# A change to a kernel

A Trainium2 kernel in Tile for eight cores. Each change is traced through the code before it is run; then its result is given, and at the end why.

## The inputs

From the reference program:

~~~python
kernel_name = 'mk_recurrent_d1_jaxref_r8_dbb3de'
_drawn_inputs = setup_float32
def setup_float32(seed: int=0):
    np.random.seed(seed)
    _w = jnp.asarray
    def _L0_attn_setup():
        import jax, jax.numpy as jnp
        import numpy as np
        D_MODEL, NUM_HEADS, D_HEAD, SEQ, BATCH = (128, 16, 64, 512, 1)
        key = jax.random.key(0)
        ks = jax.random.split(key, 5)
        scale = 1.0 / np.sqrt(D_MODEL)
        x = jax.random.normal(ks[0], (BATCH, SEQ, D_MODEL), dtype=jnp.float32)
        W_K = jax.random.normal(ks[1], (NUM_HEADS, D_HEAD, D_MODEL), dtype=jnp.float32) * scale
        W_Q = jax.random.normal(ks[2], (NUM_HEADS, D_HEAD, D_MODEL), dtype=jnp.float32) * scale
        W_V = jax.random.normal(ks[3], (NUM_HEADS, D_HEAD, D_MODEL), dtype=jnp.float32) * scale
        W_O = jax.random.normal(ks[4], (D_MODEL, NUM_HEADS * D_HEAD), dtype=jnp.float32) * scale
        return {'x': x, 'W_K': W_K, 'W_Q': W_Q, 'W_V': W_V, 'W_O': W_O}
    _L0_attn_in = _L0_attn_setup()
    def _L0_ffn_setup():
        import jax, jax.numpy as jnp
        import numpy as np
        HIDDEN = 128
        INTER = 512
        key = jax.random.key(0)
        k1, k2, k3, k4, k5 = jax.random.split(key, 5)
        hidden_states = jax.random.normal(k1, (4, 256, HIDDEN), dtype=jnp.float32)
        W1 = jax.random.normal(k2, (HIDDEN, INTER), dtype=jnp.float32) * (1.0 / np.sqrt(HIDDEN))
        b1 = jax.random.normal(k3, (INTER,), dtype=jnp.float32) * 0.02
        W2 = jax.random.normal(k4, (INTER, HIDDEN), dtype=jnp.float32) * (1.0 / np.sqrt(INTER))
        b2 = jax.random.normal(k5, (HIDDEN,), dtype=jnp.float32) * 0.02
        return {'hidden_states': hidden_states, 'W1': W1, 'b1': b1, 'W2': W2, 'b2': b2}
    _L0_ffn_in = _L0_ffn_setup()
    _d = {'L0_attn_x': _L0_attn_in['x'], 'L0_attn_W_K': _L0_attn_in['W_K'], 'L0_attn_W_Q': _L0_attn_in['W_Q'], 'L0_attn_W_V': _L0_attn_in['W_V'], 'L0_attn_W_O': _L0_attn_in['W_O'], 'L0_ffn_W1': _L0_ffn_in['W1'], 'L0_ffn_b1': _L0_ffn_in['b1'], 'L0_ffn_W2': _L0_ffn_in['W2'], 'L0_ffn_b2': _L0_ffn_in['b2']}
    _x0 = _d['L0_attn_x']
    _d['L0_attn_x'] = jax.random.normal(jax.random.fold_in(jax.random.key(0), 1), (4, 1024, 128), dtype=_x0.dtype)
    del _x0
    return _d
def setup_float32(seed=0):
    import zlib
    import numpy as np
    out = dict(_drawn_inputs(seed))
    spreads = {}
    factors = {'L0_ffn_b1': 8.0, 'L0_ffn_b2': 8.0}
    for name, (base, spread) in spreads.items():
        noise = np.random.default_rng([zlib.crc32(name.encode()), seed]).standard_normal(out[name].shape)
        drawn = base * np.exp(spread * noise) if base else spread * noise
        out[name] = jnp.asarray(drawn.astype(out[name].dtype))
    for name, factor in factors.items():
        out[name] = (out[name] * factor).astype(out[name].dtype)
    return out
def setup_inputs():
    return {k: jnp.asarray(v).astype(jnp.bfloat16) for k, v in setup_float32(0).items()}
~~~

## The kernel

This version passes the check below.

~~~python
import contextlib
import concourse.bass as bass
from concourse import mybir
from concourse.masks import make_identity
BF = mybir.dt.bfloat16
F32 = mybir.dt.float32
ACTF = mybir.ActivationFunctionType
ALU = mybir.AluOpType
ET = mybir.EngineType
ORDER = """
du du du du du du du bn.0.0 bn.0.1 ag.0.1 ag.0.0 ga.0.1 gae.0.1 wt0@z pw.0.1 wk0e gb.0.1 bn.1.1 bn.2.0 bn.1.0
ag.2.0 bn.2.1 ag.1.1 wq0e ag.1.0 ag.2.1 bn.3.1 ga.1.4 nmv.0.0 bn.3.0 gsq.0.0 du wvt@s wv0t ag.3.1 pw.1.2 wkt
nmv.0.1 ag.3.0 xt.0@z pw.2.4 nmv.1.0 nmv.1.1 gae.1.4 xt.1@z wv0e gb.1.4 wved wked xa.0 nmv.2.1 nmp.2.0 xa.1
gc.0.1 gsq.1.1 gsq.1.2 gce.0.1 kp.0.0@z nmp.3.1 ke.0.0 vp.3.0@z vp.2.0 vp.1.0 v0.1@s gsq.1.3 vq.2.0 gc.1.4@z
gce.1.4 vea.1 vqa.3.0 wqt@s wqe sc.0 v0.0 xt.2@z vqa.1.0 kp.1.0@z kp.2.0 kp.3.0@s xe.2 gw0 ex.0 vea.0 ka.3.0
ke.1.0 kp.0.1@z sc.1 ex.1 kp.1.1@z ke.2.0 sc.2 ke.0.1 ke.1.1 kp.2.1 sc.5 nmp.3.0 mk.0 xt.3 ex.2 zo.0.0 ke.2.1
xe.3 gok ex.5 av.0.1 sc.4 v0.2@z ve.2 mk.1 kp.3.1 av.0.0 xnhp sc.3 rd.0.0 zs.0.0 ke.3.1 mk.2 ex.4 kp.1.2 ex.3
sc.8 mk.3 vp.3.1@z ke.1.2 vq.3.1 sc.6 kp.0.2@z ke.0.2 ex.8 sc.9 ex.6 hp.0 zo.1.0 sc.10 ex.9 hp.1 xhp av.1.0 sc.7
ex.10 he.0 he.1 zo.2.0 kp.2.2 av.1.1 sc.12 ex.7 kp.3.2 av.2.0 sc.13 av.2.1 mk.8 mk.4 mk.10 ke.2.2 rd.1.0 zs.1.0
ke.3.2 ex.12 vp.2.1 sc.11 ex.13 rd.2.0 vp.1.1 zo.3.0 zs.2.0 zo.0.1 av.3.1 av.3.0 vq.2.1 sc.15 rd.3.0 vq.1.1
ex.11 ex.15 zs.3.0 av.4.0 av.5.1 sc.14 hp.3 hp.2 ex.14 zo.2.1 he.3 av.8.0 av.4.1 sc.19 mk.12 mk.6 he.2 sc.16
av.5.0 ex.19 ex.16 rd.0.1 av.9.1 av.8.1 av.9.0 rd.2.1 yp.1 zt.0.2.4 zs.0.1 zs.2.1 zo.1.1 sc.18 zo.3.1 sc.17
av.7.1 av.6.1 av.11.1 av.6.0 th.1 ge.1 ze.0.2.4 av.7.0 ex.18 ex.17 rd.1.1 av.11.0 kp.0.3 wot av.10.1 sc.21 ex.21
zs.1.1 sc.22 zo.0.2 av.10.0 av.12.0 av.14.1 av.13.1 ke.0.3 rd.3.1 woed zs.3.1 ex.22 kp.1.3 sc.20 zo.1.2 av.12.1
av.13.0 yp.0 ex.20 mk.15 mk.21 sc.23 sc.24 ke.1.3 mk.18 th.0 ge.0 ex.23 av.16.1 av.14.0 av.16.0 gs rd.0.2
av.17.0 av.15.0 zs.0.2 av.17.1 av.15.1 ex.24 v0.3 rd.1.2 zs.1.2 zt.0.0.2 zo.3.2 sc.27 sc.28 ex.27 av.22.0 zo.2.2
av.23.0 ex.28 ve.3 ze.0.0.2 av.19.0 kp.2.3 ke.2.3 zt.1.0.2 av.20.0 av.21.1 ze.1.0.2 av.23.1 sc.26 ex.26 mk.24
sc.25 gt zt.1.2.4 av.20.1 kp.3.3 av.18.0 sc.31 av.19.1 av.21.0 ex.25 av.22.1 ze.1.2.4 ke.3.3 av.18.1 rd.2.2
rd.3.2 zs.3.2 zs.2.2 sc.29 op.0 ex.31 op.1 ex.29 sc.30 sc.32 zo.0.3 ex.30 sg.0 zo.1.3 av.27.0 av.26.0 av.24.0
av.26.1 zt.2.0.2 av.27.1 sg.1 mk.28 mig.0 sd.0 ex.32 sc.33 zt.2.2.4 av.24.1 av.28.1 av.25.1 av.25.0 av.29.1
sc.35 ex.33 mig.1 mk.32 sc.37 ze.2.0.2 ze.2.2.4 rd.0.3 sd.1 zs.0.3 ex.35 zo.2.3 av.30.1 av.31.1 op.2 av.30.0
fi.0 sg.2 ex.37 av.32.1 sc.34 av.28.0 av.29.0 sc.36 ex.34 av.33.1 av.32.0 av.35.1 av.31.0 ex.36 sc.38 av.33.0
av.35.0 av.34.0 fi.1 av.34.1 mi.2 rd.1.3 zs.1.3 sc.39 sd.2 mk.36 zot.0 ex.38 eh.39.0 avt.37.1.0 zt.3.0.2
avt.37.0.0 avt.36.1.0 avt.38.1.0 eh.39.1 rd.2.3 zs.2.3 avt.38.0.0 zot.1 avt.36.0.1 avt.36.0.0 avt.39.1.0
avt.39.0.0 avt.36.1.1 zea.3.0.2 avt.37.0.1 avt.37.1.1 avt.38.1.1 zt.3.2.3@s zea.3.2.3 avt.39.0.1 cm rdt.0
avt.38.0.1 avt.39.1.1 zst.0 rdt.1 ztt.0 zet.0 oat.0@z zst.1 obt.0 ztt.1 oat.1 sgt.0 zet.1 obt.1 mit.0 cl sdt.0
sgt.1 mit.1 sdt.1 fi.2 fit.0 fit.1
"""
def input_shard_spec():
    return {
        "L0_attn_x": (("core_a", "core_b"), None, None),
        "L0_attn_W_K": ("hbm", None, None),
        "L0_attn_W_Q": ("hbm", None, None),
        "L0_attn_W_V": ("hbm", None, None),
        "L0_attn_W_O": (None, "hbm"),
    }
def kernel(tc, ins, outs):
    nc = tc.nc
    x, out = ins["L0_attn_x"], outs[0]
    psum = bass.MemoryType.PSUM
    with (
        contextlib.ExitStack() as ctx,
        tc.tile_pool(name="const", bufs=1) as cp,
        tc.tile_pool(name="work", bufs=2) as wp,
        tc.tile_pool(name="pt", bufs=14) as ptp,
        tc.tile_pool(name="ps_s", bufs=2, space=psum) as ps_s,
        tc.tile_pool(name="ps_z", bufs=2, space=psum) as ps_z,
        tc.tile_pool(name="ps_m", bufs=2, space=psum) as ps_m,
        tc.manual_schedule(engines={ET.PE, ET.Activation, ET.DVE, ET.Pool}),
    ):
        every = [cp.tile([128, 8, 256], BF, name=f"every{jj}") for jj in range(4)]
        minet = [cp.tile([128, 256], BF, name=f"mine{jj}") for jj in range(4)]
        evh = [cp.tile([128, 8, 128 + 4 * t], BF, name=f"evh{t}") for t in range(2)]
        mih = [cp.tile([128, 128 + 4 * t], BF, name=f"mih{t}") for t in range(2)]
        geve = cp.tile([128, 8, 512], BF, name="geve")
        pid = nc.gpsimd.partition_id()
        cc = ctx.enter_context(
            tc.collective(replica_groups=[list(range(8))], shared_outs=[e[:] for e in every[:3] + evh] + [geve[:]], sems=6)
        )
        xs = cp.tile([128, 4, 2, 128], BF, name="xs")
        xv = x[0].rearrange("(j p t) d -> p j t d", p=128, t=2)
        wq = cp.tile([128, 4, 128], BF, name="wq")
        wk = cp.tile([128, 4, 128], BF, name="wk")
        wv = cp.tile([128, 4, 128], BF, name="wv")
        wo = cp.tile([128, 4, 128], BF, name="wo")
        w1 = cp.tile([128, 4, 128], BF, name="w1")
        w2 = cp.tile([128, 4, 128], BF, name="w2")
        b1 = cp.tile([128, 4], BF, name="b1")
        b2 = cp.tile([128, 128], BF, name="b2")
        def wview(name):
            return ins[name][:, :, :].rearrange("n h d -> (n h) d").rearrange("(c p) d -> p c d", p=128)
        wkv, wqv, wvv = wview("L0_attn_W_K"), wview("L0_attn_W_Q"), wview("L0_attn_W_V")
        nc.sync.dma_start(out=xs[:, 0], in_=xv[:, 0])
        nc.sync.dma_start(out=xs[:, 1:4], in_=xv[:, 1:4])
        nc.sync.dma_start(out=wk[:, 0], in_=wkv[:, 0])
        nc.sync.dma_start(out=wq[:, 0], in_=wqv[:, 0])
        nc.sync.dma_start(out=wk[:, 1:4], in_=wkv[:, 1:4])
        nc.sync.dma_start(out=wq[:, 1:4], in_=wqv[:, 1:4])
        nc.sync.dma_start(out=wv[:], in_=wvv)
        nc.sync.dma_start(out=w1[:], in_=ins["L0_ffn_W1"][:, :].rearrange("h (c i) -> h c i", c=4))
        with nc.allow_non_contiguous_dma("small bias loads"):
            nc.sync.dma_start(out=b1[:], in_=ins["L0_ffn_b1"][:].rearrange("(c i) -> i c", c=4))
            nc.sync.dma_start(out=b2[:], in_=ins["L0_ffn_b2"][:].partition_broadcast(128))
        nc.sync.dma_start(out=w2[:], in_=ins["L0_ffn_W2"][:, :].rearrange("(c i) h -> i c h", c=4))
        nc.sync.dma_start(out=wo[:], in_=ins["L0_attn_W_O"][:, :].rearrange("d (c f) -> d c f", c=4))
        nc.scalar.preload_act_table_set("exp_and_others")
        wz = cp.tile([128, 512], BF, name="wz")
        nc.vector.memset(wz[:], 0.0)
        ident = cp.tile([128, 128], BF, name="ident")
        make_identity(nc, ident[:])
        va = cp.tile([128, 8, 8, 65], BF, name="va")
        nc.vector.memset(va[:, :, :, 64:65], 1.0)
        mv = cp.tile([128, 4, 2, 2], F32, name="mv")
        vpe = cp.tile([128, 4, 2], F32, name="vpe")
        cst = cp.tile([128, 3, 4, 2], F32, name="cst")
        nc.vector.memset(cst[:, 0], 1e-5)
        nc.vector.memset(cst[:, 1], -0.5)
        nc.vector.memset(cst[:, 2], -1.0)
        rstd = cp.tile([128, 4, 2], F32, name="rstd")
        xn = cp.tile([128, 4, 2, 128], BF, name="xn")
        xh = cp.tile([128, 4, 2, 128], F32, name="xh")
        N = {}
        def node(f):
            N[f.__name__.strip("_")] = f
            return f
        sts = {}
        nbt = cp.tile([128, 4, 2], F32, name="nbt")
        @node
        def bn(j, t):
            st = wp.tile([128, 6], F32, name="st", bufs=8)
            nc.vector.bn_stats(out=st[:], in_=xs[:, j, t])
            sts[j, t] = st
        @node
        def ag(j, t):
            nc.vector.bn_aggr(out=mv[:, j, t], in_=sts[j, t][:])
        @node
        def pw(a, b):
            nc.gpsimd.tensor_tensor(out=vpe[:, a:b], in0=mv[:, a:b, :, 1], in1=cst[:, 0, a:b], op=ALU.add)
            nc.gpsimd.tensor_tensor(out=rstd[:, a:b], in0=vpe[:, a:b], in1=cst[:, 1, a:b], op=ALU.pow)
        def norm(eng, j, t):
            eng.tensor_scalar(
                out=xn[:, j, t], in0=xs[:, j, t], scalar1=mv[:, j, t, 0:1], scalar2=rstd[:, j, t : t + 1],
                op0=ALU.subtract, op1=ALU.mult,
            )
        @node
        def nmv(j, t):
            norm(nc.vector, j, t)
        @node
        def nmp(j, t):
            norm(nc.gpsimd, j, t)
        wkT = cp.tile([128, 4, 128], BF, name="wkT")
        wqT = cp.tile([128, 4, 128], BF, name="wqT")
        wvT = cp.tile([128, 4, 128], BF, name="wvT")
        woT = cp.tile([128, 4, 128], BF, name="woT")
        gate = cp.tile([128, 4], F32, name="gate")
        gate8 = cp.tile([128, 1], F32, name="gate8")
        ps = {}
        pools = {"m": ps_m, "z": ps_z, "s": ps_s}
        sel = ["m"]
        def pm(shape, dtype, name):
            return pools[sel[0]].tile(shape, dtype, name=name, tag=sel[0])
        def trans(key, srcs):
            p = pm([128, len(srcs), 128], BF, name="tp")
            ps[key] = p
            for i, a in enumerate(srcs):
                nc.tensor.transpose(p[:, i], a, ident[:])
        @node
        def wt0():
            trans("wt0", [wk[:, 0], wq[:, 0]])
        @node
        def wk0e():
            nc.scalar.copy(wkT[:, 0:1], ps["wt0"][:, 0:1])
        @node
        def wq0e():
            nc.scalar.copy(wqT[:, 0:1], ps["wt0"][:, 1:2])
        @node
        def gw0():
            nc.vector.tensor_scalar(out=wqT[:, 0], in0=wqT[:, 0], scalar1=gate[:, 0:1], scalar2=None, op0=ALU.mult)
        @node
        def wkt():
            trans("wkt", [wk[:, c] for c in range(1, 4)])
        @node
        def wke():
            nc.scalar.copy(wkT[:, 1:4], ps["wkt"][:])
        @node
        def wqt():
            trans("wqt", [wq[:, c] for c in range(1, 4)])
        @node
        def wqe():
            nc.vector.tensor_tensor(
                out=wqT[:, 1:4], in0=ps["wqt"][:], in1=gate[:, 1:4].unsqueeze(2).to_broadcast([128, 3, 128]), op=ALU.mult
            )
        @node
        def wv0t():
            trans("wv0", [wv[:, 0]])
        @node
        def wv0e():
            nc.scalar.copy(wvT[:, 0:1], ps["wv0"][:])
        @node
        def wvt():
            trans("wvt", [wv[:, c] for c in range(1, 4)])
        @node
        def wve():
            nc.scalar.copy(wvT[:, 1:4], ps["wvt"][:])
        @node
        def wot():
            trans("wot", [wo[:, c] for c in range(4)])
        @node
        def woe():
            nc.scalar.activation(woT[:], ps["wot"][:], ACTF.Copy, scale=0.5)
        xnT = cp.tile([128, 1024], BF, name="xnT")
        kq = cp.tile([128, 4, 2, 1024], BF, name="kq")
        @node
        def xt(jj):
            trans(("xt", jj), [xn[:, jj, t] for t in range(2)])
        @node
        def xe(jj):
            nc.vector.tensor_copy(
                xnT[:, jj * 256 : jj * 256 + 256].rearrange("d (p t) -> d t p", t=2), ps["xt", jj][:]
            )
        @node
        def kp(c, jj):
            p = pm([128, 2, 256], F32, name="kqp")
            ps["kp", c, jj] = p
            cols = slice(jj * 256, jj * 256 + 256)
            for k, w in enumerate((wkT, wqT)):
                nc.tensor.matmul(p[:, k], w[:, c], xnT[:, cols], start=(k == 0), stop=(k == 1), skip_group_check=True)
        @node
        def ke(c, jj):
            nc.vector.tensor_copy(kq[:, c, :, jj * 256 : jj * 256 + 256], ps["kp", c, jj][:])
        @node
        def xa(jj):
            nc.scalar.copy(xnT[:, jj * 256 : jj * 256 + 256].rearrange("d (p t) -> d t p", t=2), ps["xt", jj][:])
        @node
        def vea(jj):
            nc.scalar.copy(
                va[:, 2 * jj : 2 * jj + 2, 0:2, 0:64], ps["v0", jj][:].rearrange("p t (h e) -> p t h e", h=2)
            )
        @node
        def vqa(c, half):
            nc.scalar.copy(
                va[:, 4 * half : 4 * half + 4, 2 * c : 2 * c + 2, 0:64],
                ps["vp", c, half][:].rearrange("p k (h e) -> p k h e", h=2),
            )
        @node
        def zea(jj, a, b):
            nc.scalar.copy(zta[:, a:b, jj], ps["zt", jj, a][:].rearrange("p (c t) q -> p c (t q)", t=2))
        @node
        def hea(k):
            nc.scalar.activation(hT[:, k], ps["hp", k][:], ACTF.Relu, bias=b1[:, k : k + 1])
        @node
        def wked():
            nc.vector.tensor_copy(wkT[:, 1:4], ps["wkt"][:])
        @node
        def wved():
            nc.vector.tensor_copy(wvT[:, 1:4], ps["wvt"][:])
        @node
        def wv0ed():
            nc.vector.tensor_copy(wvT[:, 0:1], ps["wv0"][:])
        @node
        def woed():
            nc.vector.tensor_scalar(out=woT[:], in0=ps["wot"][:], scalar1=0.5, scalar2=None, op0=ALU.mult)
        @node
        def nb(j):
            nc.vector.scalar_tensor_tensor(
                out=nbt[:, j], in0=mv[:, j, :, 0], scalar=-1.0, in1=rstd[:, j], op0=ALU.mult, op1=ALU.mult
            )
        @node
        def nma(j, t):
            nc.scalar.activation(
                xn[:, j, t], xs[:, j, t], ACTF.Identity, bias=nbt[:, j, t : t + 1], scale=rstd[:, j, t : t + 1]
            )
        @node
        def ka(c, jj):
            nc.scalar.copy(kq[:, c, :, jj * 256 : jj * 256 + 256], ps["kp", c, jj][:])
        @node
        def v0(jj):
            p = pm([128, 2, 128], F32, name="v0p")
            ps["v0", jj] = p
            for t in range(2):
                kt = 2 * jj + t
                nc.tensor.matmul(
                    p[:, t], xnT[:, kt * 128 : kt * 128 + 128], wvT[:, 0],
                    start=(t == 0), stop=(t == 1), skip_group_check=True,
                )
        @node
        def ve(jj):
            nc.vector.tensor_copy(
                va[:, 2 * jj : 2 * jj + 2, 0:2, 0:64], ps["v0", jj][:].rearrange("p t (h e) -> p t h e", h=2)
            )
        @node
        def vp(c, half):
            p = pm([128, 4, 128], F32, name="vp")
            ps["vp", c, half] = p
            for i in range(4):
                kt = 4 * half + i
                nc.tensor.matmul(
                    p[:, i], xnT[:, kt * 128 : kt * 128 + 128], wvT[:, c],
                    start=(i == 0), stop=(i == 3), skip_group_check=True,
                )
        @node
        def vq(c, half):
            nc.vector.tensor_copy(
                va[:, 4 * half : 4 * half + 4, 2 * c : 2 * c + 2, 0:64],
                ps["vp", c, half][:].rearrange("p k (h e) -> p k h e", h=2),
            )
        avg = cp.tile([128, 128], BF, name="avg")
        nc.vector.memset(avg[:], 1.0 / 128.0)
        xnh = cp.tile([128, 512], BF, name="xnh")
        hT = cp.tile([128, 4, 512], BF, name="hT")
        gm = cp.tile([128, 512], BF, name="gm")
        g = cp.tile([128, 2, 512], BF, name="g")
        @node
        def xnhp():
            nc.gpsimd.tensor_copy(out=xnh[:], in_=xnT[:, bass.ds((pid % 2) * 512, 512)])
        @node
        def xhp():
            nc.gpsimd.tensor_scalar(out=xh[:], in0=xs[:], scalar1=0.5, scalar2=0.0, op0=ALU.mult, op1=ALU.add)
        @node
        def hp(k):
            p = pm([128, 512], F32, name="hp")
            ps["hp", k] = p
            nc.tensor.matmul(p[:], w1[:, k], xnh[:], start=True, stop=True)
        @node
        def he(k):
            nc.vector.tensor_scalar(
                out=hT[:, k], in0=ps["hp", k][:], scalar1=b1[:, k : k + 1], scalar2=0.0, op0=ALU.add, op1=ALU.max
            )
        @node
        def yp(jl):
            p = pm([128, 2, 128], F32, name="yp")
            ps["yp", jl] = p
            nc.tensor.matmul(
                p[:], avg[:], b2[:].unsqueeze(1).to_broadcast([128, 2, 128]), start=True, stop=False, skip_group_check=True
            )
            for t in range(2):
                for k in range(4):
                    hv = hT[:, k, jl * 256 : jl * 256 + 256].rearrange("i (p t) -> i t p", t=2)
                    nc.tensor.matmul(
                        p[:, t], hv[:, t], w2[:, k], start=False, stop=(t == 1 and k == 3), skip_group_check=True
                    )
        @node
        def th(jl):
            t = wp.tile([128, 2, 128], F32, name="th")
            ps["th", jl] = t
            nc.scalar.activation(t[:], ps["yp", jl][:], ACTF.Tanh, scale=0.5)
        @node
        def ge(jl):
            nc.vector.scalar_tensor_tensor(
                out=gm[:, jl * 256 : jl * 256 + 256].rearrange("p (t d) -> p t d", t=2), in0=ps["th", jl][:], scalar=1.0,
                in1=ps["yp", jl][:], op0=ALU.add, op1=ALU.mult,
            )
        @node
        def gs():
            inc = cc.remote_dma_broadcast_einops(geve[:], gm[:], remote_sem=cc.sems[4], repeat="R p f -> S p R f")
            cc.wait_inc(cc.sems[4], inc, acquire=[geve[:]])
        @node
        def gt():
            nc.gpsimd.tensor_copy(out=g[:], in_=geve[:, bass.ds((pid // 2) * 2, 2), :])
        units = []
        for jj in range(4):
            for c in range(4):
                units.append((jj, c, [2 * jj, 2 * jj + 1], True))
                for k in range(0, 2 * jj, 2):
                    units.append((jj, c, [k, k + 1], False))
        n = len(units)
        LD, LU = n - 4, n - 1
        pts = {}
        one = cp.tile([128, 128], BF, name="one")
        nc.vector.memset(one[:], 1.0)
        onef = cp.tile([128, 128], F32, name="onef")
        nc.vector.memset(onef[:], 1.0)
        @node
        def sc(u):
            jj, c, kts, diag = units[u]
            p = ps_s.tile([128, 2, 512], F32, name="sp", tag="s")
            ps["sc", u] = p
            for i, kt in enumerate(kts):
                q0 = 128 if (diag and i == 1) else 0
                w = 256 - q0
                o = i * 256
                if u == LD:
                    o = 0 if i else 128
                for hh in range(2):
                    rows = slice(hh * 64, hh * 64 + 64)
                    nc.tensor.matmul(
                        p[:, hh, o : o + w],
                        kq[rows, c, 0, kt * 128 : kt * 128 + 128],
                        kq[rows, c, 1, jj * 256 + q0 : jj * 256 + 256],
                        start=(i == 0), stop=(i == 1), skip_group_check=True,
                    )
        @node
        def ex(u):
            pt = ptp.tile([128, 2, 512], BF, name="pt")
            w = 384 if units[u][3] else 512
            o = 128 if u == LD else 0
            nc.scalar.activation(
                pt[:, :, o : o + w], ps["sc", u][:, :, 0:w], ACTF.Exp, scale=gate8[:, 0:1] if u == 0 else 0.125
            )
            pts[u] = pt
        @node
        def eh(u, t):
            if t == 0:
                pts[u] = ptp.tile([128, 2, 512], BF, name="pt")
            nc.scalar.activation(
                pts[u][:].rearrange("p h (t i q) -> p h t i q", t=2, i=2)[:, :, t],
                ps["sc", u][:].rearrange("p h (i q t) -> p h t i q", t=2, i=2)[:, :, t], ACTF.Exp, scale=0.125,
            )
        @node
        def mk(u):
            pt = pts[u]
            if u == LD:
                nc.gpsimd.memset(pt[:, :, 0:128], 0.0)
                v = pt[:, :, 128:384].rearrange("p h (s q) -> p h s q", s=2)
            else:
                v = pt[:].rearrange("p h (s q) -> p h s q", s=2)[:, :, :, 0:128]
            nc.gpsimd.affine_select(
                out=v, in_=v, pattern=[[0, 2], [0, 2], [1, 128]], compare_op=ALU.is_ge, fill=0.0,
                base=0, channel_multiplier=-1,
            )
        cur = {}
        rden = cp.tile([128, 4, 4, 2, 2], F32, name="rden")
        zsb = {c: cp.tile([128, 4, 2, 2, 64], BF, name=f"zs{c}") for c in range(4)}
        zta = cp.tile([128, 4, 4, 256], BF, name="zta")
        ok = cp.tile([128, 64], F32, name="ok")
        gok = cp.tile([128, 1], F32, name="gok")
        okm = cp.tile([128, 1], F32, name="okm")
        def check(o, r, seed, res):
            nc.vector.tensor_scalar(out=o, in0=r, scalar1=1e-30, scalar2=seed, op0=ALU.is_ge, op1=ALU.mult)
            nc.vector.scalar_tensor_tensor(out=o, in0=r, scalar=1e30, in1=o, op0=ALU.is_le, op1=ALU.mult)
            nc.vector.tensor_reduce(out=res, in_=o, op=ALU.min, axis=mybir.AxisListType.X)
        @node
        def cm():
            r = rden[:].rearrange("p c j t h -> p (c j t h)")
            check(ok[:, 0:60], r[:, 0:60], gok[:], okm[:])
        @node
        def cl():
            r = rden[:].rearrange("p c j t h -> p (c j t h)")
            nc.vector.tensor_scalar(
                out=mih[1][:, 128:132], in0=r[:, 60:64], scalar1=okm[:], scalar2=None, op0=ALU.mult
            )
        ga = cp.tile([128, 2, 4, 128], BF, name="ga")
        gq = cp.tile([128, 4], F32, name="gq")
        @node
        def ga_(a, b):
            p = ps_s.tile([128, 2, 512], F32, name="gap", tag="s")
            ps["ga", a] = p
            for c in range(a, b):
                for hh in range(2):
                    rows = slice(hh * 64, hh * 64 + 64)
                    nc.tensor.matmul(
                        p[:, hh, (c - a) * 128 : (c - a) * 128 + 128], wq[rows, c], wk[rows, c],
                        start=(c == a), stop=(c == b - 1), skip_group_check=True,
                    )
        @node
        def gae(a, b):
            nc.scalar.copy(
                ga[:, :, a:b], ps["ga", a][:, :, 0 : (b - a) * 128].rearrange("p h (c e) -> p h c e", e=128)
            )
        @node
        def gb(a, b):
            p = ps_s.tile([128, 2, 512], F32, name="gbp", tag="s")
            ps["gb", a] = p
            for c in range(a, b):
                for hh in range(2):
                    nc.tensor.matmul(
                        p[:, hh, (c - a) * 128 : (c - a) * 128 + 128], ga[:, hh, c], ga[:, hh, c],
                        start=(c == a), stop=(c == b - 1), skip_group_check=True,
                    )
        @node
        def gsq(a, c):
            junk = wp.tile([128, 2, 128], F32, name="gjunk")
            nc.scalar.activation(
                junk[:], ps["gb", a][:, :, (c - a) * 128 : (c - a) * 128 + 128], ACTF.Square, accum_out=gq[:, c : c + 1]
            )
        @node
        def gc(a, b):
            p = pm([128, 4], F32, name="gcp")
            ps["gc", a] = p
            nc.tensor.matmul(p[:, a:b], onef[:], gq[:, a:b], start=True, stop=True)
        @node
        def gce(a, b):
            if a == 0:
                nc.vector.tensor_scalar(
                    out=gate8[:], in0=ps["gc", a][:, 0:1], scalar1=400.0, scalar2=0.125, op0=ALU.is_le, op1=ALU.mult
                )
            nc.vector.tensor_scalar(
                out=gate[:, a:b], in0=ps["gc", a][:, a:b], scalar1=400.0, scalar2=None, op0=ALU.is_le
            )
        @node
        def gok_():
            nc.vector.tensor_reduce(out=gok[:], in_=gate[:], op=ALU.min, axis=mybir.AxisListType.X)
        left = {(c, jj): 2 * jj + 2 for c in range(4) for jj in range(4)}
        lefth = [8, 8]
        begun = set()
        @node
        def zo(c, jj):
            ps["z", c, jj] = ps_z.tile([128, 2, 2, 65], F32, name="zp", tag="z")
        @node
        def zot(t):
            ps["zt", t] = ps_z.tile([128, 2, 65], F32, name="zp", tag="z")
        @node
        def av(u, i):
            jj, c, kts, diag = units[u]
            z = ps["z", c, jj]
            left[c, jj] -= 1
            last = left[c, jj] == 0
            st = (c, jj) not in begun
            begun.add((c, jj))
            pt = pts[u]
            kt = kts[i]
            for hh in range(2):
                for t in range(2):
                    if diag and i == 1:
                        if t == 0:
                            continue
                        lhs = pt[:, hh, 256:384]
                    else:
                        lhs = pt[:, hh, i * 256 + t * 128 : i * 256 + t * 128 + 128]
                    nc.tensor.matmul(
                        z[:, t, hh], lhs, va[:, kt, 2 * c + hh], start=st, stop=last, skip_group_check=True
                    )
                    st = False
        @node
        def avt(u, i, t):
            jj, c, kts, diag = units[u]
            z = ps["zt", t]
            lefth[t] -= 1
            start, stop = t not in begun, lefth[t] == 0
            begun.add(t)
            for hh in range(2):
                if u == LU:
                    lhs = pts[u][:].rearrange("p h (t i q) -> p h t i q", t=2, i=2)[:, hh, t, i]
                else:
                    o = 256 * i if u != LD else 256 - 256 * i
                    lhs = pts[u][:, hh, o : o + 256].rearrange("p (q t) -> p t q", t=2)[:, t]
                nc.tensor.matmul(
                    z[:, hh], lhs, va[:, kts[i], 2 * c + hh], start=bool(start and hh == 0),
                    stop=bool(stop and hh == 1), skip_group_check=True,
                )
        @node
        def rdt(t):
            nc.vector.reciprocal(rden[:, 3, 3, t], ps["zt", t][:, :, 64])
        @node
        def zst(t):
            nc.vector.tensor_tensor(
                out=zsb[3][:, 3, t], in0=ps["zt", t][:, :, 0:64],
                in1=rden[:, 3, 3, t].unsqueeze(2).to_broadcast([128, 2, 64]), op=ALU.mult,
            )
        zth = [cp.tile([128, 128], BF, name=f"zth{t}") for t in range(2)]
        @node
        def ztt(t):
            trans(("ztt", t), [zsb[3][:, 3, t].rearrange("p h e -> p (h e)")])
        @node
        def zet(t):
            nc.vector.tensor_copy(zth[t][:], ps["ztt", t][:, 0])
        @node
        def oat(t):
            p = pm([128, 128], F32, name="op")
            ps["ot", t] = p
            for c in range(3):
                zv = zta[:, c, 3].rearrange("f (p t) -> f t p", t=2)
                nc.tensor.matmul(p[:], zv[:, t], woT[:, c], start=(c == 0), stop=False, skip_group_check=True)
        @node
        def obt(t):
            nc.tensor.matmul(ps["ot", t][:], zth[t][:], woT[:, 3], start=False, stop=True, skip_group_check=True)
        @node
        def sgt(t):
            s = wp.tile([128, 128], F32, name="sgt")
            ps["sgt", t] = s
            nc.vector.tensor_tensor(
                out=s[:], in0=ps["ot", t][:], in1=g[:, 1, 256 + t * 128 : 384 + t * 128], op=ALU.mult
            )
        @node
        def mit(t):
            nc.vector.tensor_tensor(out=mih[t][:, 0:128], in0=ps["sgt", t][:], in1=xh[:, 3, t], op=ALU.add)
        @node
        def mig(jj):
            nc.gpsimd.tensor_tensor(
                out=minet[jj][:, 0:256].rearrange("p (t d) -> p t d", t=2), in0=ps["sg", jj][:], in1=xh[:, jj], op=ALU.add
            )
        @node
        def sdt(t):
            sem = sems[3] if t == 0 else sems[5]
            inc = cc.remote_dma_broadcast_einops(evh[t][:], mih[t][:], remote_sem=sem, repeat="R p f -> S p R f")
            cc.wait_inc(sem, inc, acquire=[evh[t][:]])
        ob3 = cp.tile([128, 4, 256], BF, name="ob3")
        @node
        def fit(t):
            ev = evh[t][:, :, 0:128].rearrange("p (b h) f -> p b h f", h=2)
            ov = out[:, 768:1024, :].rearrange("b (p t) d -> p b (t d)", t=2)
            for b in (slice(0, 2), slice(2, 4)) if t else (slice(0, 4),):
                nc.vector.tensor_tensor(
                    out=ob3[:, b, t * 128 : t * 128 + 128], in0=ev[:, b, 0], in1=ev[:, b, 1], op=ALU.add
                )
                if t:
                    nc.sync.dma_start(out=ov[:, b], in_=ob3[:, b])
        @node
        def rd(c, jj):
            nc.vector.reciprocal(rden[:, c, jj], ps["z", c, jj][:, :, :, 64])
        @node
        def zs(c, jj):
            nc.vector.tensor_tensor(
                out=zsb[c][:, jj], in0=ps["z", c, jj][:, :, :, 0:64],
                in1=rden[:, c, jj].unsqueeze(3).to_broadcast([128, 2, 2, 64]), op=ALU.mult,
            )
        @node
        def zt(jj, a, b):
            trans(
                ("zt", jj, a),
                [zsb[c][:, jj, t].rearrange("p h e -> p (h e)") for c in range(a, b) for t in range(2)],
            )
        @node
        def ze(jj, a, b):
            nc.vector.tensor_copy(zta[:, a:b, jj], ps["zt", jj, a][:].rearrange("p (c t) q -> p c (t q)", t=2))
        sems = list(cc.sems)
        ops = {}
        @node
        def op(jj):
            p = pm([128, 2, 128], F32, name="op")
            ps["o", jj] = p
            for c in range(4):
                zv = zta[:, c, jj].rearrange("f (p t) -> f t p", t=2)
                for t in range(2):
                    nc.tensor.matmul(
                        p[:, t], zv[:, t], woT[:, c], start=(c == 0 and t == 0), stop=(c == 3 and t == 1),
                        skip_group_check=True,
                    )
        @node
        def sg(jj):
            t = wp.tile([128, 2, 128], F32, name="sg")
            ps["sg", jj] = t
            nc.vector.tensor_tensor(
                out=t[:], in0=ps["o", jj][:],
                in1=g[:, jj // 2, (jj % 2) * 256 : (jj % 2) * 256 + 256].rearrange("p (t d) -> p t d", t=2), op=ALU.mult,
            )
        @node
        def mi(jj):
            nc.vector.tensor_tensor(
                out=minet[jj][:, 0:256].rearrange("p (t d) -> p t d", t=2), in0=ps["sg", jj][:], in1=xh[:, jj], op=ALU.add
            )
        @node
        def sd(jj):
            inc = cc.remote_dma_broadcast_einops(every[jj][:], minet[jj][:], remote_sem=sems[jj], repeat="R p f -> S p R f")
            cc.wait_inc(sems[jj], inc, acquire=[every[jj][:]])
        @node
        def fi(jj):
            ob = wp.tile([128, 4, 256], BF, name="ob", bufs=4)
            ev = every[jj][:, :, 0:256].rearrange("p (b h) f -> p b h f", h=2)
            ov = out[:, jj * 256 : jj * 256 + 256, :].rearrange("b (p t) d -> p b (t d)", t=2)
            for h in ((slice(0, 2), slice(2, 4)) if jj == 3 else (slice(0, 4),)):
                nc.vector.tensor_tensor(out=ob[:, h], in0=ev[:, h, 0], in1=ev[:, h, 1], op=ALU.add)
                nc.sync.dma_start(out=ov[:, h], in_=ob[:, h])
        warm = {}
        @node
        def du():
            p = ps_z.tile([128, 512], F32, name="warm", tag="z")
            nc.tensor.matmul(p[:], wz[:, 0:128], wz[:], start=True, stop=True)
        for name in ORDER.split():
            name, _, pool = name.partition("@")
            sel[0] = pool or "m"
            f, *a = name.split(".")
            N[f](*map(int, a))
        sel[0] = "m"
        oke = cp.tile([128, 8, 4], BF, name="oke")
        oki = cp.tile([128, 8, 4], BF, name="oki")
        er = evh[1][:, :, 128:132]
        nc.vector.tensor_scalar(out=oki[:], in0=er, scalar1=1e-30, scalar2=None, op0=ALU.is_ge)
        nc.vector.scalar_tensor_tensor(out=oke[:], in0=er, scalar=1e30, in1=oki[:], op0=ALU.is_le, op1=ALU.mult)
        fp = ps_m.tile([1, 32], F32, name="fp", tag="m")
        nc.tensor.matmul(fp[:], one[:, 0:1], oke[:].rearrange("p r c -> p (r c)"), start=True, stop=True)
        fsum = cp.tile([1, 1], F32, name="fsum")
        nc.vector.tensor_reduce(out=fsum[:], in_=fp[:], op=ALU.add, axis=mybir.AxisListType.X)
        bad = cp.tile([1, 1], mybir.dt.int32, name="bad")
        nc.vector.tensor_scalar(out=bad[:], in0=fsum[:], scalar1=4095.5, scalar2=None, op0=ALU.is_lt)
        badv = nc.values_load(bad[0:1, 0:1], min_val=0, max_val=1)
        ctx.close()
        with tc.If(badv > 0):
            zf = cp.tile([128, 4, 8, 2, 64], BF, name="zf")
            tri = cp.tile([128, 1920], F32, name="tri")
            low = cp.tile([128, 1920], F32, name="low")
            nc.vector.memset(tri[:], 1.0)
            nc.gpsimd.affine_select(
                out=tri[:], in_=tri[:], pattern=[[-1, 1920]], compare_op=ALU.is_ge, fill=0.0, base=896,
                channel_multiplier=1,
            )
            nc.vector.tensor_scalar(out=low[:], in0=tri[:], scalar1=-1.0, scalar2=1e10, op0=ALU.add, op1=ALU.mult)
            for c in range(4):
                tp = ps_m.tile([128, 128], BF, name="fwq", tag="m")
                nc.tensor.transpose(tp[:], wq[:, c], ident[:])
                nc.vector.tensor_copy(wqT[:, c], tp[:])
                p = ps_s.tile([128, 1024], F32, name="fq", tag="s")
                for k0 in (0, 512):
                    nc.tensor.matmul(p[:, k0 : k0 + 512], wqT[:, c], xnT[:, k0 : k0 + 512], start=True, stop=True)
                nc.vector.tensor_copy(kq[:, c, 1], p[:])
            kqh = cp.tile([64, 4, 2, 1024], BF, name="kqh")
            nc.sync.dma_start(out=kqh[:], in_=kq[64:128])
            with tc.For_i(0, 32) as it:
                c, qt = it // 8, it % 8
                for hh in range(2):
                    p = ps_s.tile([128, 1024], F32, name="fs", tag="s")
                    kv = (kqh[:] if hh else kq[0:64]).rearrange("r c k n -> r (c k n)")
                    for k0 in (0, 512):
                        nc.tensor.matmul(
                            p[:, k0 : k0 + 512], kv[:, bass.ds(c * 2048 + 1024 + qt * 128, 128)],
                            kv[:, bass.ds(c * 2048 + k0, 512)], start=True, stop=True,
                        )
                    sc = wp.tile([128, 1024], F32, name="fsc")
                    nc.vector.tensor_tensor(out=sc[:], in0=p[:], in1=tri[:, bass.ds(896 - qt * 128, 1024)], op=ALU.mult)
                    nc.vector.tensor_tensor(out=sc[:], in0=sc[:], in1=low[:, bass.ds(896 - qt * 128, 1024)], op=ALU.add)
                    mx = wp.tile([128, 1], F32, name="fmx")
                    nc.vector.tensor_reduce(out=mx[:], in_=sc[:], op=ALU.max, axis=mybir.AxisListType.X)
                    nc.vector.tensor_scalar(out=mx[:], in0=mx[:], scalar1=-0.125, scalar2=None, op0=ALU.mult)
                    pr = wp.tile([128, 1024], BF, name="fpr")
                    den = wp.tile([128, 1], F32, name="fden")
                    nc.scalar.activation(pr[:], sc[:], ACTF.Exp, bias=mx[:], scale=0.125, accum_out=den[:])
                    nc.vector.reciprocal(den[:], den[:])
                    tp = ps_m.tile([128, 8, 128], BF, name="ftp", tag="m")
                    for kt in range(8):
                        nc.tensor.transpose(tp[:, kt], pr[:, kt * 128 : kt * 128 + 128], ident[:])
                    pT = wp.tile([128, 8, 128], BF, name="fpT")
                    nc.vector.tensor_copy(pT[:], tp[:])
                    z = ps_z.tile([128, 64], F32, name="fz", tag="z")
                    for kt in range(8):
                        vv = va[:, kt].rearrange("p i e -> p (i e)")
                        nc.tensor.matmul(
                            z[:], pT[:, kt], vv[:, bass.ds((c * 2 + hh) * 65, 64)], start=(kt == 0), stop=(kt == 7)
                        )
                    zv = zf[:].rearrange("p c q h e -> p (c q h e)")
                    nc.vector.tensor_scalar(
                        out=zv[:, bass.ds(c * 1024 + qt * 128 + hh * 64, 64)], in0=z[:], scalar1=den[:], scalar2=None,
                        op0=ALU.mult,
                    )
            for c in range(4):
                zsb[c] = zf[:, c].rearrange("p (j t) h e -> p j t h e", t=2)
            for jj in range(4):
                for a in (0, 2):
                    zt(jj, a, a + 2)
                    ze(jj, a, a + 2)
                for f in (op, sg, mi):
                    f(jj)
            with tc.collective(replica_groups=[list(range(8))], shared_outs=[e[:] for e in every], sems=4) as c2:
                for jj in range(4):
                    inc = c2.remote_dma_broadcast_einops(
                        every[jj][:], minet[jj][:], remote_sem=c2.sems[jj], repeat="R p f -> S p R f"
                    )
                    c2.wait_inc(c2.sems[jj], inc, acquire=[every[jj][:]])
            for jj in range(4):
                fi(jj)
~~~

## The check

Each version is built for the chip and then run in the instruction-level simulator with its race detector on. The run must end, and the outputs must be finite and agree with the reference within bounds. A version can fail by a data race, a semaphore race, a deadlock, NaN or inf, wrong values, a read of memory that it has not written, or a refusal by the build. The simulator fills memory that was never written with NaN and refuses most reads of bytes that still belong to an earlier tile. Tile gives a tile its slot at its first write; tiles of one tag take their slots in the order in which the code first writes them, while other ready work may be reordered; a deadlock over slots is found when the kernel is built.

## Change 1, to the kernel above

~~~diff
--- before.py
+++ after.py
@@ -499,16 +499,15 @@
             begun.add((c, jj))
             pt = pts[u]
             kt = kts[i]
-            for hh in range(2):
-                for t in range(2):
-                    if diag and i == 1:
-                        if t == 0:
-                            continue
-                        lhs = pt[:, hh, 256:384]
-                    else:
-                        lhs = pt[:, hh, i * 256 + t * 128 : i * 256 + t * 128 + 128]
+            for t in range(2):
+                if diag and i == 1 and t == 0:
+                    continue
+                o = 256 if diag and i == 1 else i * 256 + t * 128
+                for a, hh in ((0, 0), (1, 1), (0, 1), (1, 0)):
+                    rows = slice(a * 64, a * 64 + 64)
                     nc.tensor.matmul(
-                        z[:, t, hh], lhs, va[:, kt, 2 * c + hh], start=st, stop=last, skip_group_check=True
+                        z[:, t, hh], pt[rows, hh, o : o + 128], va[rows, kt, 2 * c + hh],
+                        start=st, stop=last, skip_group_check=True,
                     )
                     st = False
         @node
@@ -518,15 +517,16 @@
             lefth[t] -= 1
             start, stop = t not in begun, lefth[t] == 0
             begun.add(t)
-            for hh in range(2):
+            for a, hh in ((0, 0), (1, 1), (0, 1), (1, 0)):
+                rows = slice(a * 64, a * 64 + 64)
                 if u == LU:
-                    lhs = pts[u][:].rearrange("p h (t i q) -> p h t i q", t=2, i=2)[:, hh, t, i]
+                    lhs = pts[u][rows].rearrange("p h (t i q) -> p h t i q", t=2, i=2)[:, hh, t, i]
                 else:
                     o = 256 * i if u != LD else 256 - 256 * i
-                    lhs = pts[u][:, hh, o : o + 256].rearrange("p (q t) -> p t q", t=2)[:, t]
+                    lhs = pts[u][rows, hh, o : o + 256].rearrange("p (q t) -> p t q", t=2)[:, t]
                 nc.tensor.matmul(
-                    z[:, hh], lhs, va[:, kts[i], 2 * c + hh], start=bool(start and hh == 0),
-                    stop=bool(stop and hh == 1), skip_group_check=True,
+                    z[:, hh], lhs, va[rows, kts[i], 2 * c + hh], start=bool(start and a == hh == 0),
+                    stop=bool(stop and a and not hh), skip_group_check=True,
                 )
         @node
         def rdt(t):
~~~

### Trace

1. The diff, in order.
   - Hunk 1, `av`: the loop over `hh` then `t` becomes `t` outside and four pairs `(a, hh)` inside. Each K=128 matmul becomes two K=64 matmuls over `rows = slice(a * 64, a * 64 + 64)` of `pt` and `va`. The output is `z[:, t, hh]` of the `ps_z` tile `[128, 2, 2, 65]` F32; `st` and `last` still give the flags.
   - Hunk 2, `avt`: the same split with the same four pairs. The output is `z[:, hh]` of the `[128, 2, 65]` F32 tile, and start and stop are rewritten. No pool, tag, shape, semaphore or `ORDER` entry changes.

2. Unit numbering. jj=0 gives u 0..3, jj=1 gives 4..11, jj=2 gives 12..23 and jj=3 gives 24..39. So n=40, `LD`=36 and `LU`=39. `av` serves u 0..35 and `avt` serves 36..39.

3. Are the slices of `pt` the same data? For `av.0.1` (diag, i=1), t=0 is skipped and t=1 takes `o = 256`, which is columns 256:384 as before. For `av.0.0`, o is 0 and then 128. For `av.5.1` (not diag), o is 256 and then 384. All lie inside what `ex` writes for the units of `av`: 0:384 for a diagonal unit and 0:512 otherwise. The two halves of rows, 0:64 and 64:128, cover the 128 keys once per `hh`: `hh=0` gets a=0 first and a=1 fourth; `hh=1` gets a=1 second and a=0 third. The sum over keys is complete.

4. Are the operands legal? Stationary `pt[rows, hh, o : o + 128]` is 64 partitions by 128 columns, and moving `va[rows, kt, 2 * c + hh]` is 64 by 65. Both start at partition 0 or both at 64, so the row tile agrees. The output covers 128 partitions from 0. `sc` already uses operands at partitions 64:128, with `kq[rows, ...]`. In `avt`, `pts[u][rows].rearrange(...)[:, hh, t, i]` keeps partitions in dim 0 and yields `[64, 128]`. No refusal follows.

5. Do the accumulate flags survive? In `av`, for the first call `av.0.1` on (c=0, jj=0): `st` is True. The pair (0,0) at t=1 has start, which clears the bits of the whole bank on all four quadrants, and `z[:, 1, 0]` is overwritten. Pair (1,1) finds clear bits in `z[:, 1, 1]` and overwrites; (0,1) adds there; (1,0) adds to `z[:, 1, 0]`. Then `av.0.0` comes with `st` False: t=0 overwrites on its first touch of each column and adds on the second, and t=1 adds. `left[0, 0]` goes 2, 1, 0, so `last` is True on `av.0.0`; the flag does nothing on the chip. In `avt`, `a == hh == 0` picks the first pair for start, and `a and not hh` picks (1,0), the fourth, for stop; `lefth[t]` runs from 8 to 0 over four units and two i. If the matmuls wrote one after another, the numbers would be right.

6. Where do the outputs lie? `zo` allocates `[128, 2, 2, 65]` F32: 260 words, 1040 bytes per partition, one 2 KiB bank. `zot` allocates `[128, 2, 65]`, 520 bytes, one bank. So within a call every matmul writes the same bank on all four quadrants, whichever `a` it has.

7. Can the row halves run at once? The pairs are issued as (a=0, hh=0), (a=1, hh=1), (a=0, hh=1), (a=1, hh=0), so the row group alternates between partitions 0..63 and 64..127 at every step. The Trainium skill (TensorE: Matmul & The Clock Gate) says that small-K matmuls whose operands lie in distinct row groups run concurrently, starting about 4 ns apart. It adds that they start and end in program order, but an order of starts and ends does not keep their streams of writes apart. A moving operand of 65 columns takes about 27 ns at 2.4 GHz, so the second stream overlaps the first.

8. Does that overlap hit one bank? For `av.0.1`, t=1: the first matmul is row tile 0 writing words 130..194 of the bank (`z[:, 1, 0]`). The second is row tile 64 writing words 195..259 (`z[:, 1, 1]`). The columns are disjoint but the bank and the quadrants are the same. The third, row tile 0, then adds into words 195..259, which the second may still be writing. The fourth, row tile 64, adds into 130..194 beside the third.
   The Trainium skill (PSUM — Partial Sum Buffer) states that different row tiles may not access one bank at the same time, that software must order them, and that two TensorE writes from different row tiles of one tiling mode into one bank and quadrant raise the collision error at four or more fp32 columns per matmul. Here there are 65.

9. Is there an ordering between them? All four are on the tensor queue, with no semaphore or other engine between them in the printed lines. Tile gives two tensor instructions on one tile queue order only, and that is named as not enough across row tiles; the remedy there is a separate PSUM tile for each row tile. Here the two row tiles share `z`. Nothing orders the writes.

10. Is the existing row-split code a precedent? `sc` writes `p[:, hh, o : o + w]` with `rows` chosen by `hh`, in a tile `[128, 2, 512]` F32. Each `hh` is 2048 bytes, so row tile 0 has one bank and row tile 64 the next. `ga_` has the same layout: `wq[rows, c]` into `p[:, hh, ...]`. There each row tile owns a bank. Pairing `a` with a different `hh` in the new code does not copy that property, since both `hh` of `z` share a bank.

11. Remaining places. `avt.37.1.0` repeats the pattern: `z[:, 0]` from rows 0:64, then `z[:, 1]` from rows 64:128, one bank of 520 bytes. Successive calls also join a row-64 tail, (1,0), to a row-0 head, (0,0), on the same bank when `t` advances inside `av`. The readers `rd`, `zs`, `rdt` and `zst` still depend on the last writers of the tile. Slots of tags `z` and `pt` are taken and released in the same order, since no tile was added; no deadlock arises. `va` and `pt` rows are all written before use as before, so no unwritten read appears. The block under `tc.If(badv > 0)` uses K=128 matmuls and is untouched.

12. Weighing. Values, flags, slices and legality hold under serial execution. The fault is the unordered pair of row-tile writes into one bank, first met at `av.0.1` and present in every `av` and `avt` call, whatever the schedule, since the pairs are adjacent in queue order. The collision error would be its consequence on a chip. The forecast is a PSUM bank conflict reported as a race; the residual doubt is whether the simulator's detector covers two writes of the same engine.

Verdict before the run: it fails with a data race (chance of passing: 7 in 100).

### Result

The version failed with a data race.

~~~text
concourse.bass_interp.WorkerRaceCondition: Worker process crashed during simulation: 1 (exit code 1), 2 (exit code 1), 3 (exit code 1), 4 (exit code 1), 5 (exit code 1), 6 (exit code 1), 7 (exit code 1), 8 (exit code 1)
Worker 1 raised bass_rust.PsumBankConflict: PSUM bank conflict (core 0): PE WRITE(zp_415) and the earlier PE WRITE(zp_415) both use PSUM bank 5, partitions 0-31, and nothing orders them: the earlier instruction is PE instruction #184 and engine PE is only synchronized with PE instructions through #154. PSUM collision: two Tensor Engine matmuls from different row tiles (stationary operands at SBUF partitions 0 and 64, tiling mode 64x128) write the same PSUM bank quadrant (partitions 0-127 and 0-127) without ordering. The PE array runs different row tiles of one tiling mode concurrently; on trn2 [cut]
Prior Instruction I-421 :  PE Matmult out=[dt.float32@zp_415_set+130:[[260, 128], [1, 65]]] in=[dt.bfloat16@va_161_set+520:[[4160, 64], [1, 65]], dt.bfloat16@pt_374_set+256:[[1024, 64], [1, 128]]] start_tensor_calc=True stop_tensor_calc=False tile_size=(64, 128) tile_position=(0, 0) ldweights=False  layer=timed_kernel
Current Instruction I-422 :  PE Matmult out=[dt.float32@zp_415_set+195:[[260, 128], [1, 65]]] in=[dt.bfloat16@va_161_set+266825:[[4160, 64], [1, 65]], dt.bfloat16@pt_374_set+66304:[[1024, 64], [1, 128]]] start_tensor_calc=False stop_tensor_calc=False tile_size=(64, 128) tile_position=(64, 0) ldweights=False  layer=timed_kernel
Prior Instruction Traceback:
File "kernel.py", line 653, in kernel
N[f](*map(int, a))
File "kernel.py", line 508, in av
nc.tensor.matmul(
~~~

## Trying a fix

Steps 7 to 9 found it: I-421 writes `zp_415` at word 130 from row 0, I-422 at word 195 from row 64, both in bank 5, with PE synchronized only through #154, not #184. The message is cut. Both row halves, in `av` and `avt`, need ordering through another engine.

~~~diff
--- before.py
+++ after.py
@@ -483,4 +483,6 @@
         left = {(c, jj): 2 * jj + 2 for c in range(4) for jj in range(4)}
         lefth = [8, 8]
+        half = {}
+        fen = cp.tile([128, 2, 2, 1], F32, name="fen")
         begun = set()
         @node
@@ -500,15 +502,19 @@
             pt = pts[u]
             kt = kts[i]
-            for t in range(2):
-                if diag and i == 1 and t == 0:
-                    continue
-                o = 256 if diag and i == 1 else i * 256 + t * 128
-                for a, hh in ((0, 0), (1, 1), (0, 1), (1, 0)):
-                    rows = slice(a * 64, a * 64 + 64)
-                    nc.tensor.matmul(
-                        z[:, t, hh], pt[rows, hh, o : o + 128], va[rows, kt, 2 * c + hh],
-                        start=st, stop=last, skip_group_check=True,
-                    )
-                    st = False
+            ts = (1,) if diag and i == 1 else (0, 1)
+            r = half.get((c, jj), 0)
+            half[c, jj] = 1 - r
+            for a in (r, 1 - r):
+                if a != r:
+                    nc.vector.tensor_copy(fen[:, ts[0] : 2], z[:, ts[0] : 2, :, 0:1])
+                rows = slice(a * 64, a * 64 + 64)
+                for t in ts:
+                    o = 256 if diag and i == 1 else i * 256 + t * 128
+                    for hh in range(2):
+                        nc.tensor.matmul(
+                            z[:, t, hh], pt[rows, hh, o : o + 128], va[rows, kt, 2 * c + hh],
+                            start=st, stop=(t == 1 and hh == 1), skip_group_check=True,
+                        )
+                        st = False
         @node
         def avt(u, i, t):
@@ -518,5 +524,9 @@
             start, stop = t not in begun, lefth[t] == 0
             begun.add(t)
-            for a, hh in ((0, 0), (1, 1), (0, 1), (1, 0)):
+            r = half.get(t, 0)
+            half[t] = 1 - r
+            for a, hh in ((r, 0), (r, 1), (1 - r, 0), (1 - r, 1)):
+                if a != r and hh == 0:
+                    nc.vector.tensor_copy(fen[:, 0], z[:, :, 0:1])
                 rows = slice(a * 64, a * 64 + 64)
                 if u == LU:
@@ -526,6 +536,6 @@
                     lhs = pts[u][rows, hh, o : o + 256].rearrange("p (q t) -> p t q", t=2)[:, t]
                 nc.tensor.matmul(
-                    z[:, hh], lhs, va[rows, kts[i], 2 * c + hh], start=bool(start and a == hh == 0),
-                    stop=bool(stop and a and not hh), skip_group_check=True,
+                    z[:, hh], lhs, va[rows, kts[i], 2 * c + hh], start=bool(start and a == r and hh == 0),
+                    stop=(hh == 1), skip_group_check=True,
                 )
         @node
~~~

Each call finishes one row half; a Vector read of `z` waits for it, and the other half waits for that read. The next call on the tile resumes with the half used last, so every switch is ordered. PSUM stays at eight banks and `fen` takes little SBUF. The risks are a refused read of an open accumulation, or a queue cycle through the 80 added Vector reads; each seems less likely than a pass. Chance of passing: 74 in 100.

The patched version passed the check.

The run confirms that the matmuls split by rows, with a Vector read of `z` at each switch of half, build, raise no conflict and keep the outputs within bounds; the patched version was not run on a chip. The patch cures the fault in `av` and `avt`. It keeps the 64-partition operands but gives up any overlap of the two halves on one tile. It adds 88 Vector reads, not 80: one in each of the 72 `av` calls and the 16 `avt` calls. Ordering through another engine is one remedy and not a need, since a separate PSUM tile for each row tile would also keep the writes apart. No run tested the `av` and `avt` hunks separately.

## Why change 1 failed

Different row tiles of one tiling mode must not write one PSUM bank and quadrant unless something orders them, and queue order on the tensor engine does not. The Trainium skill's PSUM page states the rule. Before the change each matmul into `z` took all 128 partitions, so a single row tile wrote the bank.

A chip would be harmed as well: that page reports error 1004, measured on trn2, for such writes at four or more fp32 columns per matmul.

The trace in hindsight. Steps 6 to 9 decided it, and their offsets match the run. Recounted, the 40 units, `LD`=36, `LU`=39, the 1040 and 520 bytes and the 8 `avt` calls per `t` hold. One statement is false: step 11 says that the block under `tc.If(badv > 0)` uses K=128 matmuls, but its score matmuls take `kq[0:64]` and `kqh`, a tile of 64 partitions, so they have K=64. Both operands start at partition 0, so those matmuls use one row tile, and the verdict does not rest on that statement.

The result settles step 12's doubt whether the detector covers two writes of one engine: it does, across row tiles. It also agrees with step 10, since `sc` and `ga_` give each row tile its own bank. The conflict that step 11 expects in `avt` was not reached by the failing run; those lines have the same shape, and the patched version orders them too. Step 9 names a separate PSUM tile for each row tile as the remedy. The patched version keeps one `z` and places a Vector read between the halves instead, which the detector accepted as order. No step rested on left-out lines.

To carry over. When a matmul is split along its contraction into row tiles at partitions 0 and 64, check that matmuls of different row tiles never write one PSUM bank and quadrant without ordering, even at disjoint columns; queue order on the tensor engine does not separate them.
